# A change to a kernel

A Trainium2 kernel in raw Bass. Each change is traced through the code before it is run; then its result is given, and at the end why.

## The inputs

From the reference program:

~~~python
kernel_name = 'mk_gnn_resnorm_d2_gnn_r8_c6bc2f'
~~~

The reference program's inputs, by name, type and shape:

~~~text
x: float32 [6250, 128]
src: int32 [100000]
dst: int32 [100000]
edge_attr_32: float32 [100000, 32]
edge_weight1: float32 [100000, 1]
node_vec1: float32 [6250, 1]
L0_gnn_W: float32 [128, 128]
L0_gnn_b: float32 [128]
L1_gnn_w_src: float32 [128, 128]
L1_gnn_b_src: float32 [128]
L1_gnn_w_dst: float32 [128, 128]
L1_gnn_fc_w1: float32 [32, 64]
L1_gnn_fc_b1: float32 [64]
L1_gnn_fc_w2: float32 [64, 64]
L1_gnn_fc_b2: float32 [64]
L1_gnn_fc_w3: float32 [64, 128]
L1_gnn_fc_b3: float32 [128]
L1_gnn_w_sep: float32 [128, 256]
L1_gnn_b_sep: float32 [256]
L1_gnn_alpha_dot: float32 [1, 8, 16]
L1_gnn_w_proj: float32 [128, 128]
L1_gnn_b_proj: float32 [128]
~~~

## The kernel

This version passes the check below. Parts that the changes do not touch are left out, as marked.

~~~python
import numpy as np
from contextlib import ExitStack
N_NODES, N_EDGES, C = 6250, 100000, 128
P = 128
NB = (N_NODES + P - 1) // P
NP = NB * P
GE = 512
TPG = GE // P
NG = (N_EDGES + GE - 1) // GE
EP = NG * GE
NT = EP // P
# ... lines 12 to 17 stand in the diff
CB = 7
NCH = NB // CB
CC = CB * P
H, K = 8, 16
# ... lines 22 to 30 stand in the diff
    f32, bf16, i32 = mybir.dt.float32, mybir.dt.bfloat16, mybir.dt.int32
    ALU, ACT, AX = mybir.AluOpType, mybir.ActivationFunctionType, mybir.AxisListType
    ds = bass.ds
    g_tab = nc.dram_tensor("g_tab", [NP, C], f32, kind="Internal").ap()
    ms_tab = nc.dram_tensor("ms_tab", [NP, C], f32, kind="Internal").ap()
# ... lines 36 to 38 left out
    sbuf = lambda name, shape, dt, st=top: st.enter_context(nc.sbuf_tensor(name, shape, dt))
    sem = lambda name: top.enter_context(nc.semaphore(name))
    with top:
        acc = sbuf("acc", [P, 2, NW], f32)
        g_nodes = acc[:, 1, 0:NP].rearrange("p (b c) -> p b c", c=C)
# ... lines 44 to 49 stand in the diff
        win_f = sbuf("win_f", [P, NG + 2], f32)
        last_f = sbuf("last_f", [P, NG], f32)
# ... lines 52 to 58 stand in the diff
        ident = sbuf("ident", [P, P], f32)
        dis = sbuf("dis", [P, NB], f32)
        slot_first = sbuf("slot_first", [P, 2, NG], f32)
        slot_prev = sbuf("slot_prev", [P, 2, NG], f32)
# ... lines 63 to 66 left out
        onehot = sbuf("onehot", [P, 2, TPG, WIN], f32)
# ... lines 68 to 76 left out
        w_proj = sbuf("w_proj", [P, C], f32)
        b_gcn, b_src, b_proj = (sbuf(n, [P, C], f32) for n in ("b_gcn", "b_src", "b_proj"))
# ... lines 79 to 95 stand in the diff
            h1 = sbuf("h1", [P, 2 * P], f32, st)
# ... lines 97 to 114 stand in the diff
            md_lz = sbuf("md_lz", [P, 2, C], bf16, st)
            hotT = sbuf("hotT", [P, 2, GE], bf16, st)
            msg = sbuf("msg", [P, 2, GE], f32, st)
            pre = sbuf("pre", [P, 2, GE], f32, st)
# ... lines 119 to 125 stand in the diff
            seg_max = sbuf("seg_max", [GPS * H, GE], f32, st)
            shifted = sbuf("shifted", [GPS * H, GE], f32, st)
            p_row = sbuf("p_row", [GPS * H, GE], f32, st)
            p_edge = sbuf("p_edge", [P, TPG, GPS, H], f32, st)
        ps = top.enter_context(nc.psum_tensor("psum", [P, 8, 512], f32))
        psflat = ps[:].rearrange("p b n -> p (b n)")
# ... lines 132 to 137 left out
        s_hot = sem("s_degree_onehots")
# ... lines 139 to 141 left out
        s_gtab = sem("s_g_table_stored")
# ... lines 143 to 146 left out
        s_hot1, s_sum1, s_acc1 = sem("s_onehot1"), sem("s_sum1"), sem("s_acc1")
        s_l1, s_a1, s_l2, s_a2, s_l3, s_rad = (sem(n) for n in (
            "s_mlp1", "s_silu1", "s_mlp2", "s_silu2", "s_mlp3", "s_radial"))
        s_stage, s_t1, s_xin, s_x1, s_t2, s_x1T, s_mm, s_mso, s_mdo, s_mdp, s_x1c = (sem(n) for n in (
            "s_staged", "s_sums_turned", "s_x_chunk", "s_x1_chunk", "s_x1_turned", "s_x1T",
            "s_tables_product", "s_ms_ready", "s_md_ready", "s_md_parts", "s_x1_kept"))
        s_mst, s_mdt, s_padded = sem("s_ms_table_stored"), sem("s_md_table_stored"), sem("s_md_table_padded")
        s_zero = sem("s_acc_zeroed")
        s_ln1, s_ln2 = sem("s_ln_variance"), sem("s_ln_sqrt")
        s_g2 = [sem(f"s_pass2_rows_{j}") for j in range(2)]
        s_dst2, s_md2, s_rad2 = ([sem(f"s_{n}_loaded_{j}") for j in range(2)] for n in ("dst_row", "md_rows", "radial"))
        s_hotT, s_x, s_m, s_sepa, s_sepv, s_pre, s_held, s_u, s_sc = (sem(n) for n in (
            "s_hotT", "s_msg_sum", "s_msg", "s_alpha", "s_value", "s_pre", "s_held", "s_act", "s_scores"))
        s_v, s_agg, s_accd = sem("s_weighted"), sem("s_aggregated"), sem("s_accumulated")
        s_seg, s_sccopy, s_turn, s_shift, s_exp, s_back, s_p = (sem(n) for n in (
            "s_segment_rows", "s_scores_copied", "s_scores_turned", "s_shifted", "s_exp", "s_p_turned", "s_p"))
# ... lines 163 to 170 stand in the diff
        bcast = lambda ap, n: ap.partition_broadcast(n)
        loads = [
# ... lines 173 to 176 left out
            (w_alpha[:], a["w_alpha"]), (w_value[:], a["w_value"]), (w_proj[:], a["w_proj"]),
            (b_gcn[:], a["b_gcn"].partition_broadcast(P)), (b_src[:], a["b_src"].partition_broadcast(P)),
# ... lines 179 to 184 stand in the diff
        placed += [(w2_bd[FC * t:FC * t + FC, FC * t:FC * t + FC], a["fc_w2"]) for t in range(2)]
        placed += [(a_dot[K * h:K * h + K, h:h + 1], a["alpha_dot"][K * h:K * h + K, :]) for h in range(H)]
        N_IN = 16 * (len(loads) + len(placed))
        def node_rows(tab, c):
            return tab[0:NP, :].rearrange("(b p) c -> p b c", p=P)[:, ds(c * CB, CB), :]
# ... lines 190 to 201 stand in the diff
                    for j in range(2):
                        step(b, pair * 2 + j, pair, j, *parts)
# ... lines 204 to 218 left out
        def _(sp):
# ... lines 220 to 247 left out
                    load_ea(q * 2 + (j + 2), j)
            for j in range(2):
# ... lines 250 to 262 stand in the diff
            for j in range(2):
                sp.wait_ge(s_st1[j], 16 * (NG // 2))
            def load_dst(g, j):
                sp.dma_start(dst_row[:, j, :], a["dst_row"][:, ds(g * GE, GE)].partition_broadcast(P)).then_inc(s_dst2[j], 16)
# ... lines 267 to 302 left out
            sp.wait_ge(s_shift, NSB - 1)
            seg_load(NSB - 1)
            with sp.Fori(2, PPS - 1) as k:
                for j in range(2):
                    next_loads(k * 2 + (j + (NSB - 1) * GPS), j)
# ... lines 308 to 325 stand in the diff
            def gathers(tab, sems, used, copies_before):
                R = len(sems)
                def copy_list(g, n):
                    nc.gpsimd.tensor_copy(idx[:, n * TPG:(n + 1) * TPG], src_i[:, ds(g * TPG, TPG)]).then_inc(s_idx, 1)
# ... lines 330 to 349 left out
                with pool.Fori(1, NG // 4) as i:
                    step(i, False)
# ... lines 352 to 376 stand in the diff
            pool.wait_ge(s_idx, NG + 1)
            gathers(ms_tab, s_g2, s_x, NG + 1)
            pool.wait_ge(s_accd, NG)
            nc.gpsimd.memset(expand[:], 0.0).then_inc(s_p_own, 1)
            pool.wait_ge(s_p_own, 2)
# ... lines 382 to 387 stand in the diff
            pe.wait_ge(s_w0, 16)
            def xw(c, first):
# ... lines 390 to 392 left out
                for i in range(CB):
                    last = mm(psflat[:, i * P:i * P + P], xT[:, i * P:i * P + P], w_gcn[:], start=True, stop=True)
                last.then_inc(s_xw, 1)
            xw(0, True)
            with pe.Fori(1, NCH) as c:
                xw(c, False)
# ... lines 399 to 405 stand in the diff
            deg(1, 1, False, False)
            with pe.Fori(1, DEG_STEPS // 2 - 1) as q:
# ... lines 408 to 420 left out
            def group1(i, n, first):
# ... lines 422 to 437 left out
                for t in range(TPG):
                    last = mm(ps[:, 0, 0:WIN], gath[:, n, t, :], onehot[:, j, t, :], start=t == 0, stop=t == TPG - 1)
                last.then_inc(s_sum1, 1)
            for n in range(4):
                group1(0, n, True)
            with pe.Fori(1, NG // 4) as i:
# ... lines 444 to 464 stand in the diff
                pe.wait_ge(s_hotT, g + 1)
                mm(ps[:, j, :], md_hm[:, j, :], hotT[:, j, :], start=True, stop=False)
                mm(ps[:, j, :], md_lz[:, j, :], hotT[:, j, :], start=False, stop=False)
                for t in range(TPG):
                    last = mm(ps[:, j, t * P:t * P + P], gath[:, j, t, :], ident[:], is_transpose=True, start=False, stop=t == TPG - 1)
                last.then_inc(s_x, 1)
            def sep_of(g, j):
# ... lines 472 to 475 left out
                for t in range(TPG):
                    last = mm(ps[:, 3, t * P:t * P + P], msg[:, j, t * P:t * P + P], w_value[:], start=True, stop=True)
                last.then_inc(s_sepv, 1)
            def score_of(g, k, j):
                pe.wait_ge(s_u, g + 1)
                for t in range(TPG):
                    last = mm(ps[:, 4, ds(k * (TPG * H) + t * H, H)], act_a[:, j, t * P:t * P + P], a_dot[:],
                              start=True, stop=True)
                last.then_inc(s_sc, 1)
            def agg_of(g, j):
                pe.wait_ge(s_v, g + 1)
                wait_past(pe, s_accd, g)
# ... lines 488 to 494 stand in the diff
                g = b * GPS + k
# ... lines 496 to 505 left out
                if sm == 1:
                    pe.wait_ge(s_sccopy, b)
                    for t in range(TPG):
                        last = nc.tensor.transpose(ps[0:GPS * H, 6, t * P:t * P + P], scores[:, t, :], ident[:])
                    last.then_inc(s_turn, 1)
                if sm == 2:
                    pe.wait_ge(s_exp, b)
# ... lines 513 to 530 stand in the diff
            with act.Fori(0, NCH) as c:
                act.wait_ge(s_xw, c + 1)
                nc.scalar.copy(g_nodes[:, ds(c * CB, CB), :].rearrange("p b c -> p (b c)"), psflat[:, 0:CC]).then_inc(s_xw_copied, 1)
            act.wait_ge(s_deg, DEG_STEPS)
            af(dis[:], ps[:, 7, 0:NB], ACT.Sqrt, bias=1.0).then_inc(s_sqrt, 1)
            def group1(q, j, first):
# ... lines 537 to 544 left out
                af(h2[:], ps[:, 2, 0:2 * P], ACT.Silu, bias=b2_2[:]).then_inc(s_a2, 1)
            for j in range(2):
                group1(0, j, True)
# ... lines 548 to 575 stand in the diff
                wait_past(act, s_accd, g)
# ... lines 577 to 579 left out
                nc.scalar.copy(acc[:, :, ds(w + 1, WIN - 1)], sums[:, :, 1:WIN]).then_inc(s_accd, 1)
# ... lines 581 to 597 left out
            act.wait_ge(s_zero, 1)
            all_steps4(act, step4)
            for n in range(3):
# ... lines 601 to 610 stand in the diff
            tt, ts, stt = V.tensor_tensor, V.tensor_scalar, V.scalar_tensor_tensor
            own = [0]
            def chain(ins):
                own[0] += 1
                ins.then_inc(s_v_own, 1)
# ... lines 616 to 634 stand in the diff
# ... lines 635 to 638 left out
            dve.wait_ge(s_xw_copied, NCH)
            tt(g_nodes, g_nodes, dis[:].unsqueeze(2).broadcast_to([P, NB, C]), ALU.mult).then_inc(s_g, 1)
# ... lines 641 to 644 left out
            V.memset(dst_rel[:, NT:], 0.0)
            V.tensor_copy(dst_rel[:, 0:NT], dst_i[:])
            ts(b_alpha_half[:], b_alpha[:], 0.5, None, ALU.mult)
            ts(a_dot[:], a_dot[:], 0.4, None, ALU.mult)
            chain(V.memset(neg_edge[:], -BIG))
            chain(ts(part_w[0:WIN, :], part_f[0:WIN, :], 0.0, None, ALU.add))
            chain(ts(part_w[WIN:P, :], part_f[WIN:P, :], float(WIN), None, ALU.subtract))
            ts(win_iota[:], win_f[:], part_w[:], None, ALU.add)
# ... lines 653 to 658 left out
            def radial(g, q, j):
# ... lines 660 to 663 left out
                stt(halves(mrad[:, j, :]), ps[:, 3:5, 0:2 * P], b3[:], halves(ea_row[:, j, :]), ALU.add, ALU.mult).then_inc(s_rad, 1)
            def group1(q, j, first):
                g = q * 2 + j
                if not (first and j == 0):
# ... lines 668 to 679 stand in the diff
            with dve.Fori(2, NG // 2) as q:
# ... lines 681 to 728 stand in the diff
            def hotT_of(g, q, j):
                dve.wait_ge(s_dst2[j], q * 16 + 16)
                ts(hotT[:, j, :], dst_row[:, j, :], win_iota[:, ds(g, 1)], None, ALU.is_equal).then_inc(s_hotT, 1)
            def values_of(g, place, j):
                dve.wait_ge(s_held, g + 1)
# ... lines 734 to 740 stand in the diff
                dve.wait_ge(s_seg, b * 16 + 16)
                inner = neg_edge[:, 1:GE]
                tt(inner, seg_row[:, 1:GE], seg_row[:, 0:GE - 1], ALU.not_equal).then_inc(s_sm, 1)
                dve.wait_ge(s_sm, b * 4 + 1)
                ts(inner, inner, -BIG, None, ALU.mult).then_inc(s_sm, 1)
# ... lines 746 to 755 left out
            def step4(b, k, pair, j, x, sep, sc, val, sm):
# ... lines 757 to 774 left out
                if sm == 1:
                    dve.wait_ge(s_sc, b * GPS)
                    V.tensor_copy(scores[:].rearrange("p t (g h) -> p g t h", g=GPS),
                                  ps[:, 4, 0:GPS * TPG * H].rearrange("p (g t h) -> p g t h", g=GPS, t=TPG)).then_inc(s_sccopy, 1)
# ... lines 779 to 782 left out
# ... lines 783 to 789 stand in the diff
            V.memset(chained, 0.0)
# ... lines 791 to 796 stand in the diff
            chain(tt(cont[:, n1], win_f[:, n1], last_f[:, n0], ALU.is_equal))
# ... lines 798 to 820 left out
            chain(ts(tmp, fresh, 1.0, -1.0, ALU.subtract, ALU.mult))
# ... lines 822 to 858 stand in the diff
# ... lines 859 to 863 left out
    src = np.concatenate([v["src"].astype(np.int32), np.zeros(pad, np.int32)])
    dst = np.concatenate([v["dst"].astype(np.int32), np.full(pad, NP - 1, np.int32)])
# ... lines 866 to 892 left out
~~~

## The check

Each version is built for the chip and then run in the instruction-level simulator with its race detector on. The run must end, and the outputs must be finite and agree with the reference within bounds. A version can fail by a data race, a semaphore race, a deadlock, NaN or inf, wrong values, a read of memory that it has not written, or a refusal by the build. The simulator fills memory that was never written with NaN and refuses most reads of bytes that still belong to an earlier tile.

## Change 1, to the kernel above

~~~diff
--- before.py
+++ after.py
@@ -12,6 +12,7 @@
 NSB, GPS = 14, 14
 PPS = GPS // 2
 WB = 7
+WB_ACT, WB_DVE, WB_POOL = 11, 9, 8
 WIN = 64
 HOLD, LAG = 16, 17
 NW = NP + WIN
@@ -22,9 +23,12 @@
 RAD, FC = 32, 64
 DEG_T = 14
 DEG_STEPS = NT // DEG_T
+HALF = NP // (NG // 2)
+DP = NP * 8 // P
 BIG = 1.0e30
 LN_EPS = 1e-5
-assert NSB * GPS == NG and NCH * CB == NB and DEG_STEPS * DEG_T == NT
+assert NSB * GPS == NG and NCH * CB == NB and DEG_STEPS * DEG_T == NT and HALF * (NG // 2) == NP and C % HALF == 0
+assert (WB_ACT + WB_DVE + WB_POOL) * WB == NG and DP * P == NP * 8
 def build(nc, a, out):
     import concourse.bass as bass
     from concourse import mybir
@@ -44,6 +48,7 @@
         x1_nodes = sbuf("x1_nodes", [P, NB, C], f32)
         hold = sbuf("hold", [P, HOLD, GE], f32)
         gcn_acc = hold[:].rearrange("p a b -> p (a b)")[:, 0:NW]
+        ratio8 = hold[:].rearrange("p a b -> p (a b)")
         src_i = sbuf("src_i", [P, NT + TPG], i32)
         dst_rel = sbuf("dst_rel", [P, NT + 2 * TPG], f32)
         win_i = sbuf("win_i", [P, NG + 2], i32)
@@ -52,7 +57,6 @@
         win_iota = sbuf("win_iota", [P, NG + 2], f32)
         iota_i = sbuf("iota_i", [P, P], i32)
         iota_f = sbuf("iota_f", [P, P], f32)
-        iota_b = sbuf("iota_b", [P, P], bf16)
         part_i = sbuf("part_i", [P, 1], i32)
         part_f = sbuf("part_f", [P, 1], f32)
         part_w = sbuf("part_w", [P, 1], f32)
@@ -79,17 +83,21 @@
         b1_2, b2_2, b3, b_alpha, b_alpha_half, b_value = (sbuf(n, [P, 1], f32) for n in (
             "b1_2", "b2_2", "b3", "b_alpha", "b_alpha_half", "b_value"))
         neg_edge = sbuf("neg_edge", [GPS * H, GE + 1], f32)
-        small = sbuf("small", [P, 64], f32)
+        h_to_hv = sbuf("h_to_hv", [H, P], f32)
+        bv_to_hv = sbuf("bv_to_hv", [H, P], f32)
+        hv_to_h = sbuf("hv_to_h", [P, H], f32)
+        ones_row = sbuf("ones_row", [1, P], f32)
         marks = sbuf("marks", [P, 4], f32)
         zeros = sbuf("zeros", [WIN, 3, C], bf16)
         with ExitStack() as st:
             dst_i = sbuf("dst_i", [P, NT], i32, st)
             lo_i, hi_i = (sbuf(n, [P, NT], i32, st) for n in ("lo_i", "hi_i"))
-            lo_f = sbuf("lo_f", [P, NT], f32, st)
+            lo_b = sbuf("lo_b", [P, NT], bf16, st)
+            iota_rep = sbuf("iota_rep", [P, P, DEG_T], bf16, st)
             hi_b = sbuf("hi_b", [P, NT], bf16, st)
             last_i = sbuf("last_i", [P, NG], i32, st)
-            lo_hot = sbuf("lo_hot", [P, 2, DEG_T, P], bf16, st)
-            hi_hot = sbuf("hi_hot", [P, 2, DEG_T, NB], bf16, st)
+            lo_hot = sbuf("lo_hot", [P, 2, P, DEG_T], bf16, st)
+            hi_hot = sbuf("hi_hot", [P, 2, NB, DEG_T], bf16, st)
             xT = sbuf("xT", [P, CC], f32, st)
             attr = sbuf("attr", [P, 2, P], f32, st)
             ea_row = sbuf("ea_row", [P, 2, GE], f32, st)
@@ -97,18 +105,24 @@
             h2 = sbuf("h2", [P, 2 * P], f32, st)
         with ExitStack() as st:
             stage = sbuf("stage", [P, CC], f32, st)
-            x_chunk = sbuf("x_chunk", [P, CB, C], f32, st)
             y = sbuf("y", [P, CB, C], f32, st)
-            y2 = sbuf("y2", [P, CB, C], f32, st)
-            xc = sbuf("xc", [P, CB, C], f32, st)
-            x1T = sbuf("x1T", [P, CC], f32, st)
-            ms_out = sbuf("ms_out", [P, CB, C], f32, st)
-            md_out = sbuf("md_out", [P, CB, C], f32, st)
-            md_parts = sbuf("md_parts", [P, CB, 3, C], bf16, st)
-            expand = sbuf("expand", [GPS * H, GPS, P], f32, st)
-            mrg = [sbuf(f"merge_{n}", [P, NG], f32, st) for n in range(12)]
-            mrg2 = sbuf("mrg2", [P, 2, NG], f32, st)
-            totals = sbuf("totals", [P, 2, NG], f32, st)
+            bn = sbuf("bn", [P, CB, 6], f32, st)
+            mean_var = sbuf("mean_var", [P, CB, 2], f32, st)
+            std, rstd, shift = (sbuf(n, [P, CB], f32, st) for n in ("std", "rstd", "shift"))
+            with ExitStack() as st3:
+                xc = sbuf("xc", [P, CB, C], f32, st3)
+                x1T = sbuf("x1T", [P, CC], f32, st3)
+                ms_out = sbuf("ms_out", [P, 2, CB, C], f32, st3)
+                md_rest = sbuf("md_rest", [P, CB, C], f32, st3)
+                md_parts = sbuf("md_parts", [P, 2, CB, 3, C], bf16, st3)
+            with ExitStack() as st5:
+                scaled = sbuf("scaled", [P, CC], f32, st5)
+                out_c = sbuf("out_c", [P, 2, CB, C], f32, st5)
+                expand = sbuf("expand", [GPS * H, GPS, P], f32, st5)
+                mrg = [sbuf(f"merge_{n}", [P, NG], f32, st5) for n in range(12)]
+                mrg2 = sbuf("mrg2", [P, 2, NG], f32, st5)
+                totals = sbuf("totals", [P, 2, NG], f32, st5)
+                den_p = sbuf("den_p", [P, 3, DP], f32, st5)
         with ExitStack() as st:
             dst_row = sbuf("dst_row", [P, 2, GE], i32, st)
             md_hm = sbuf("md_hm", [P, 2, C], bf16, st)
@@ -119,7 +133,7 @@
             tanh = sbuf("tanh", [P, 2, GE], f32, st)
             act_a = sbuf("act_a", [P, 2, GE], f32, st)
             wval = sbuf("wval", [P, 2, GE], f32, st)
-            wts = sbuf("wts", [P, 2, GE], f32, st)
+            wts = sbuf("wts", [P, 2, TPG, H], f32, st)
             scores = sbuf("scores", [P, TPG, GPS * H], f32, st)
             seg_row = sbuf("seg_row", [GPS * H, GE], i32, st)
             fwd = sbuf("fwd", [GPS * H, GE], f32, st)
@@ -163,8 +177,12 @@
         s_mx, s_mxe, s_me, s_tot, s_wb = (sem(n) for n in (
             "s_max_product", "s_merge_shift", "s_merge_exp", "s_totals", "s_written_back"))
         s_o, s_pr, s_y, s_out = sem("s_o"), sem("s_projected"), sem("s_y_ready"), sem("s_out_stored")
-        s_sm, s_maxes, s_ln_own, s_v_own2 = (sem(n) for n in ("s_softmax_steps", "s_group_maxima", "s_norm_steps", "s_chunk_steps"))
+        s_sm, s_maxes = sem("s_softmax_steps"), sem("s_group_maxima")
+        s_stats_seen = sem("s_stats_seen")
         s_slot, s_part = sem("s_slot_seen_free"), sem("s_part_steps")
+        s_norm, s_ln3, s_ysum, s_hi, s_mid, s_mdr, s_packed, s_inv, s_unpacked, s_spread, s_scaled, s_totals = (sem(n) for n in (
+            "s_norm_steps", "s_ln_scales", "s_y_summed", "s_md_high_part", "s_md_middle_part", "s_md_rest", "s_weights_packed",
+            "s_weights_inverted", "s_weights_unpacked", "s_weights_spread", "s_scaled", "s_totals_ready"))
         s_v_own, s_a_own, s_p_own = sem("s_vector_own"), sem("s_scalar_own"), sem("s_pool_own")
         block = top.enter_context(nc.Block())
         N_IN = 0
@@ -179,6 +197,7 @@
             (b_proj[:], a["b_proj"].partition_broadcast(P)),
             (b1_2[0:FC, :], a["fc_b1"]), (b1_2[FC:2 * FC, :], a["fc_b1"]),
             (b2_2[0:FC, :], a["fc_b2"]), (b2_2[FC:2 * FC, :], a["fc_b2"]),
+            (bv_to_hv[:], a["b_value"].rearrange("p o -> o p").broadcast_to([H, P])), (x1_nodes[:], a["xN"].rearrange("(b p) c -> p b c", p=P)),
             (b3[:], a["fc_b3"]), (b_alpha[:], a["b_alpha"]), (b_value[:], a["b_value"]),
         ]
         placed = [(w1_bd[RAD * t:RAD * t + RAD, t % 2, FC * (t // 2):FC * (t // 2) + FC], a["fc_w1"]) for t in range(4)]
@@ -190,12 +209,11 @@
         def wait_past(eng, sem_, n):
             if not (isinstance(n, int) and n <= 0):
                 eng.wait_ge(sem_, n)
-        def write_back(eng, copy, half):
-            with eng.Fori(0, NG // 2 // WB) as i:
+        def write_back(eng, copy, first, end):
+            with eng.Fori(first, end) as i:
+                at = [eng.value_load(win_i[0:1, ds(i * WB + n, 1)], min_val=0, max_val=NP - 1) for n in range(WB)]
                 for n in range(WB):
-                    s = i * WB + (half * (NG // 2) + n)
-                    w = eng.value_load(win_i[0:1, ds(s, 1)], min_val=0, max_val=NP - 1)
-                    copy(acc[:, :, ds(w, 1)], totals[:, :, ds(s, 1)])
+                    copy(acc[:, :, ds(at[n], 1)], totals[:, :, ds(i * WB + n, 1)])
         def all_steps4(eng, step):
             def pairs(b, first, end, *parts):
                 with eng.Fori(first, end) as pair:
@@ -250,13 +268,11 @@
                 store1(NG - 2 + j, j)
             sp.dma_start(md_tab[NP:NW], zeros[:]).then_inc(s_padded, 16)
             with sp.Fori(0, NCH) as c:
-                sp.wait_ge(s_stage, c + 1)
-                sp.dma_start(x_chunk[:], node_rows(a["xN"], c)).then_inc(s_xin, 16)
                 sp.wait_ge(s_mso, c + 1)
-                sp.dma_start(node_rows(ms_tab, c), ms_out[:]).then_inc(s_mst, 16)
+                sp.dma_start(node_rows(ms_tab, c), ms_out[:, ds(c % 2, 1)].rearrange("p o b c -> p (o b) c")).then_inc(s_mst, 16)
                 sp.wait_ge(s_mdp, c + 1)
                 sp.dma_start(md_tab[0:NP].rearrange("(b p) n c -> p b (n c)", p=P)[:, ds(c * CB, CB), :],
-                             md_parts[:].rearrange("p b n c -> p b (n c)")).then_inc(s_mdt, 16)
+                             md_parts[:, ds(c % 2, 1)].rearrange("p o b n c -> p (o b) (n c)")).then_inc(s_mdt, 16)
             sp.wait_ge(s_mst, 16 * NCH)
             sp.wait_ge(s_mdt, 16 * NCH)
             sp.wait_ge(s_padded, 16)
@@ -308,18 +324,31 @@
             for j in range(2):
                 sp.wait_ge(s_hotT, NG - 1 + j)
                 load_dst(NG + j, j)
+            packed = lambda ap: ap.rearrange("h (i n) -> h i n", n=DP)
+            sp.wait_ge(s_wb, 3)
+            sp.dma_start(den_p[:, 0, :], packed(acc[0:H, 1, 0:NP])).then_inc(s_packed, 16)
+            sp.wait_ge(s_inv, 1)
+            sp.dma_start(packed(acc[0:H, 1, 0:NP]), den_p[:, 1, :]).then_inc(s_unpacked, 16)
+            sp.dma_start(packed(ratio8[0:H, 0:NP]), den_p[:, 2, :]).then_inc(s_unpacked, 16)
             with sp.Fori(0, NCH) as c:
                 sp.wait_ge(s_y, c + 1)
-                sp.dma_start(node_rows(out, c), xc[:]).then_inc(s_out, 16)
+                sp.dma_start(node_rows(out, c), out_c[:, ds(c % 2, 1)].rearrange("p o b c -> p (o b) c")).then_inc(s_out, 16)
             sp.wait_ge(s_out, 16 * NCH)
         @block.gpsimd
         def _(pool):
             for m in (w1_bd, w2_bd, a_dot, ident, marks):
+                nc.gpsimd.memset(m[:], 0.0)
+            nc.gpsimd.memset(ones_row[:], 1.0)
+            for m in (h_to_hv, hv_to_h):
                 last = nc.gpsimd.memset(m[:], 0.0)
             last.then_inc(s_p_own, 1)
             pool.wait_ge(s_p_own, 1)
             nc.gpsimd.affine_select(out=ident[:], in_=ident[:], compare_op=ALU.not_equal, fill=1.0, base=0,
                                     pattern=[[-1, P]], channel_multiplier=1)
+            nc.gpsimd.affine_select(out=h_to_hv[:].rearrange("p (h v) -> p h v", h=H), in_=h_to_hv[:].rearrange("p (h v) -> p h v", h=H),
+                                    compare_op=ALU.not_equal, fill=1.0, base=0, pattern=[[-1, H], [0, K]], channel_multiplier=1)
+            nc.gpsimd.affine_select(out=hv_to_h[:], in_=hv_to_h[:], compare_op=ALU.not_equal, fill=1.0, base=0,
+                                    pattern=[[-K, H]], channel_multiplier=1)
             nc.gpsimd.memset(zeros[:], 0.0)
             nc.gpsimd.iota(iota_i[:], pattern=[[1, P]], base=0, channel_multiplier=0)
             nc.gpsimd.iota(part_i[:], pattern=[[0, 1]], base=0, channel_multiplier=1).then_inc(s_const, 1)
@@ -352,25 +381,23 @@
             pool.wait_ge(s_in, N_IN)
             pool.wait_ge(s_gtab, 16)
             gathers(g_tab, s_g1, s_sum1, 0)
-            def parts(c, first):
-                pool.wait_ge(s_mdo, c + 1)
-                if not first:
-                    pool.wait_ge(s_mdt, c * 16)
+            def keep(c):
+                pool.wait_ge(s_x1, c + 1)
                 pool.sem_inc(s_slot, 1)
-                for n in range(3):
-                    ins = nc.gpsimd.tensor_copy(md_parts[:, :, n], md_out[:])
-                    if n == 2:
-                        ins.then_inc(s_mdp, 1)
-                        break
-                    ins.then_inc(s_part, 1)
-                    pool.wait_ge(s_part, c * 4 + (2 * n + 1))
-                    pool.sem_inc(s_slot, 1)
-                    nc.gpsimd.tensor_tensor(md_out[:], md_out[:], md_parts[:, :, n], ALU.subtract).then_inc(s_part, 1)
-                    pool.wait_ge(s_part, c * 4 + (2 * n + 2))
-                    pool.sem_inc(s_slot, 1)
-            parts(0, True)
+                nc.gpsimd.tensor_copy(x1_nodes[:, ds(c * CB, CB), :], xc[:]).then_inc(s_x1c, 1)
+            def last_part(c):
+                pool.wait_ge(s_mid, c + 1)
+                pool.sem_inc(s_slot, 1)
+                parts = lambda n: md_parts[:, ds(c % 2, 1), :, n].rearrange("p o b c -> p (o b) c")
+                nc.gpsimd.tensor_tensor(md_rest[:], md_rest[:], parts(1), ALU.subtract).then_inc(s_part, 1)
+                pool.wait_ge(s_part, c + 1)
+                pool.sem_inc(s_slot, 1)
+                nc.gpsimd.tensor_copy(parts(2), md_rest[:]).then_inc(s_mdp, 1)
+            keep(0)
             with pool.Fori(1, NCH) as c:
-                parts(c, False)
+                keep(c)
+                last_part(c - 1)
+            last_part(NCH - 1)
             pool.wait_ge(s_mst, 16 * NCH)
             for j in range(4):
                 pool.wait_ge(s_g1[j], 4 * TPG * NG)
@@ -382,6 +409,9 @@
             nc.gpsimd.affine_select(out=expand[:].rearrange("p g (h v) -> p g h v", h=H), in_=expand[:].rearrange("p g (h v) -> p g h v", h=H),
                                     compare_op=ALU.not_equal, fill=1.0, base=0,
                                     pattern=[[-H, GPS], [-1, H], [0, K]], channel_multiplier=1).then_inc(s_const, 1)
+            pool.wait_ge(s_tot, 1)
+            write_back(pool, nc.gpsimd.tensor_copy, WB_ACT + WB_DVE, WB_ACT + WB_DVE + WB_POOL)
+            nc.gpsimd.tensor_copy(marks[:, 2:3], marks[:, 3:4]).then_inc(s_wb, 1)
         @block.tensor
         def _(pe):
             mm = nc.tensor.matmul
@@ -399,7 +429,7 @@
             def deg(s, j, first, final):
                 pe.wait_ge(s_hot, s + 1)
                 for i in range(DEG_T):
-                    last = mm(ps[:, 7, 0:NB], lo_hot[:, j, i, :], hi_hot[:, j, i, :],
+                    last = mm(ps[:, 7, 0:NB], lo_hot[:, j, :, i], hi_hot[:, j, :, i],
                               start=first and i == 0, stop=final and i == DEG_T - 1)
                 last.then_inc(s_deg, 1)
             deg(0, 0, True, False)
@@ -444,21 +474,29 @@
                 for n in range(4):
                     group1(i, n, False)
             l3(NG - 1)
-            with pe.Fori(0, NCH) as c:
+            def turn_sums(c):
                 pe.wait_ge(s_stage, c + 1)
+                wait_past(pe, s_ysum, c)
                 for i in range(CB):
                     last = nc.tensor.transpose(psflat[:, i * P:i * P + P], stage[:, i * P:i * P + P], ident[:])
                 last.then_inc(s_t1, 1)
+            def tables(c):
                 pe.wait_ge(s_x1, c + 1)
                 for i in range(CB):
                     last = nc.tensor.transpose(psflat[:, 1024 + i * P:1024 + i * P + P], xc[:, i, :], ident[:])
                 last.then_inc(s_t2, 1)
                 pe.wait_ge(s_x1T, c + 1)
+                wait_past(pe, s_mdr, c)
                 for i in range(CB):
                     for n in range(2):
                         o = 2048 + 1024 * n + i * P
                         last = mm(psflat[:, o:o + P], x1T[:, i * P:i * P + P], w_sd[:, n * C:(n + 1) * C], start=True, stop=True)
                 last.then_inc(s_mm, 1)
+            turn_sums(0)
+            with pe.Fori(1, NCH) as c:
+                turn_sums(c)
+                tables(c - 1)
+            tables(NCH - 1)
             def x_of(g, q, j):
                 pe.wait_ge(s_g2[j], q * (16 * TPG) + 16 * TPG)
                 pe.wait_ge(s_md2[j], q * 32 + 32)
@@ -488,7 +526,7 @@
                 for t in range(TPG):
                     mm(ps[:, 5, 0:WIN], wval[:, j, t * P:t * P + P], onehot[:, j, t, :], start=t == 0, stop=t == TPG - 1)
                 for t in range(TPG):
-                    last = mm(ps[:, 5, WIN:2 * WIN], wts[:, j, t * P:t * P + P], onehot[:, j, t, :],
+                    last = mm(ps[0:H, 5, WIN:2 * WIN], wts[:, j, t, :], onehot[:, j, t, :],
                               start=t == 0, stop=t == TPG - 1)
                 last.then_inc(s_agg, 1)
             def step4(b, k, pair, j, x, sep, sc, val, sm):
@@ -513,18 +551,40 @@
                     for t in range(TPG):
                         last = nc.tensor.transpose(ps[:, 6, t * GPS * H:(t + 1) * GPS * H], p_row[:, t * P:t * P + P], ident[0:GPS * H, 0:GPS * H])
                     last.then_inc(s_back, 1)
-            pe.wait_ge(s_mso, NCH)
+            pe.wait_ge(s_zero, 1)
             all_steps4(pe, step4)
             pe.wait_ge(s_const, 2)
             for n, src in enumerate((max_first, max_last)):
                 for g in range(GPS):
                     last = mm(ps[:, n, g * NSB:(g + 1) * NSB], expand[:, g, :], src[:], start=True, stop=True)
             last.then_inc(s_mx, 1)
-            with pe.Fori(0, NCH) as c:
+            pe.wait_ge(s_accd, NG)
+            for n, src in enumerate((slot_first, slot_prev)):
+                last = mm(ps[:, 2, n * NG:(n + 1) * NG], h_to_hv[:], src[0:H, 1, :], start=True, stop=True)
+            last.then_inc(s_mx, 1)
+            pe.wait_ge(s_totals, 1)
+            mm(ps[0:H, 3, 0:NG], hv_to_h[:], totals[:, 1, :], start=True, stop=True).then_inc(s_mx, 1)
+            def spread(c):
+                wait_past(pe, s_o, c)
+                for n, (mat, src) in enumerate(((h_to_hv, acc[0:H, 1, :]), (bv_to_hv, ratio8[0:H, :]))):
+                    for o in range(0, CC, 512):
+                        w = min(512, CC - o)
+                        last = mm(psflat[:, 1024 * n + o:1024 * n + o + w], mat[:], src[:, ds(c * CC + o, w)], start=True, stop=True)
+                last.then_inc(s_spread, 1)
+            def project(c):
                 pe.wait_ge(s_o, c + 1)
+                wait_past(pe, s_ysum, c + NCH)
                 for i in range(CB):
-                    last = mm(psflat[:, 1024 + i * P:1024 + i * P + P], stage[:, i * P:i * P + P], w_proj[:], start=True, stop=True)
+                    o = 2048 + i * P
+                    mm(psflat[:, o:o + P], ones_row[:], b_proj[0:1, :], start=True, stop=False)
+                    last = mm(psflat[:, o:o + P], stage[:, i * P:i * P + P], w_proj[:], start=False, stop=True)
                 last.then_inc(s_pr, 1)
+            pe.wait_ge(s_unpacked, 32)
+            spread(0)
+            with pe.Fori(1, NCH) as c:
+                spread(c)
+                project(c - 1)
+            project(NCH - 1)
         @block.scalar
         def _(act):
             af = nc.scalar.activation
@@ -548,28 +608,46 @@
             with act.Fori(1, NG // 2) as q:
                 for j in range(2):
                     group1(q, j, False)
-            def ln_sqrt(n):
-                act.wait_ge(s_ln1, n)
-                nc.scalar.sqrt(small[:, 8:8 + CB], small[:, 0:CB]).then_inc(s_ln2, 1)
+            def normalise(n, dst, sem_):
+                act.wait_ge(s_ln1, n + 1)
+                nc.scalar.sqrt(std[:], rstd[:]).then_inc(s_ln2, 1)
+                act.wait_ge(s_ln3, n + 1)
+                for i in range(CB):
+                    last = af(dst(i), y[:, i, :], ACT.Identity, bias=shift[:, i:i + 1], scale=rstd[:, i:i + 1])
+                last.then_inc(sem_, 1)
             act.wait_ge(s_acc1, NG)
-            def chunk3(c, first):
-                if not first:
-                    act.wait_ge(s_x1, c)
+            def norm3(c):
+                wait_past(act, s_t1, c)
                 nc.scalar.copy(stage[:], gcn_acc[:, ds(c * CC, CC)]).then_inc(s_stage, 1)
-                ln_sqrt(c + 1)
+            def norm3b(c):
+                wait_past(act, s_x1c, c)
+                wait_past(act, s_t2, c)
+                normalise(c, lambda i: xc[:, i, :], s_x1)
+            def tables_x1T(c):
                 act.wait_ge(s_t2, c + 1)
-                if not first:
-                    act.wait_ge(s_mm, c)
+                wait_past(act, s_mm, c)
                 nc.scalar.copy(x1T[:], psflat[:, 1024:1024 + CC]).then_inc(s_x1T, 1)
-                act.wait_ge(s_x1, c + 1)
-                nc.scalar.copy(x1_nodes[:, ds(c * CB, CB), :], xc[:]).then_inc(s_x1c, 1)
+            def tables_parts(c, early):
+                parts = lambda n: md_parts[:, ds(c % 2, 1), :, n].rearrange("p o b c -> p (o b) c")
                 act.wait_ge(s_mm, c + 1)
-                if not first:
-                    act.wait_ge(s_mdp, c)
-                nc.scalar.copy(md_out[:], psflat[:, 3072:3072 + CC].rearrange("p (b c) -> p b c", c=C)).then_inc(s_mdo, 1)
-            chunk3(0, True)
-            with act.Fori(1, NCH) as c:
+                if not early:
+                    act.wait_ge(s_mdt, (c - 1) * 16)
+                nc.scalar.copy(parts(0), psflat[:, 3072:3072 + CC].rearrange("p (b c) -> p b c", c=C)).then_inc(s_hi, 1)
+                act.wait_ge(s_mdr, c + 1)
+                nc.scalar.copy(parts(1), md_rest[:]).then_inc(s_mid, 1)
+            norm3(0)
+            norm3b(0)
+            def chunk3(c, early):
+                norm3(c)
+                tables_x1T(c - 1)
+                norm3b(c)
+                tables_parts(c - 1, early)
+            for c in (1, 2):
+                chunk3(c, True)
+            with act.Fori(3, NCH) as c:
                 chunk3(c, False)
+            tables_x1T(NCH - 1)
+            tables_parts(NCH - 1, False)
             def accumulate(g):
                 w = act.value_load(win_i[0:1, ds(g, 1)], min_val=0, max_val=NP - 1)
                 act.wait_ge(s_agg, g + 1)
@@ -601,10 +679,16 @@
                 act.wait_ge(s_mxe, n + 1)
                 af(mrg[9 + n][:], mrg[9 + n][:], ACT.Exp).then_inc(s_me, 1)
             act.wait_ge(s_tot, 1)
-            write_back(act, nc.scalar.copy, 1)
-            nc.scalar.copy(marks[:, 2:3], marks[:, 3:4]).then_inc(s_wb, 1)
-            with act.Fori(0, NCH) as c:
-                ln_sqrt(c + (NCH + 1))
+            write_back(act, nc.scalar.copy, 0, WB_ACT)
+            nc.scalar.copy(marks[:, 0:1], marks[:, 3:4]).then_inc(s_wb, 1)
+            def norm5(c, early):
+                if not early:
+                    act.wait_ge(s_out, (c - 1) * 16)
+                normalise(c + NCH, lambda i: out_c[:, ds(c % 2, 1), i, :], s_y)
+            for c in range(2):
+                norm5(c, True)
+            with act.Fori(2, NCH) as c:
+                norm5(c, False)
         @block.vector
         def _(dve):
             V = nc.vector
@@ -616,19 +700,18 @@
                 dve.wait_ge(s_v_own, own[0])
             dve.wait_ge(s_const, 1)
             dve.wait_ge(s_in0, 16)
-            V.tensor_copy(iota_b[:], iota_i[:])
+            V.tensor_copy(iota_rep[:], iota_i[:].unsqueeze(2).broadcast_to([P, P, DEG_T]))
             V.tensor_copy(iota_f[:], iota_i[:])
             ts(lo_i[:], dst_i[:], P - 1, None, ALU.bitwise_and)
             chain(ts(hi_i[:], dst_i[:], 7, None, ALU.arith_shift_right))
             V.tensor_copy(hi_b[:], hi_i[:])
-            chain(V.tensor_copy(lo_f[:], lo_i[:]))
+            chain(V.tensor_copy(lo_b[:], lo_i[:]))
             def hots(s, j, first):
                 if not first:
                     dve.wait_ge(s_deg, s - 1)
-                for i in range(DEG_T):
-                    ts(lo_hot[:, j, i, :], iota_b[:], lo_f[:, ds(s * DEG_T + i, 1)], None, ALU.is_equal)
-                tt(hi_hot[:, j], iota_b[:, 0:NB].unsqueeze(1).broadcast_to([P, DEG_T, NB]),
-                   hi_b[:, ds(s * DEG_T, DEG_T)].unsqueeze(2).broadcast_to([P, DEG_T, NB]), ALU.is_equal).then_inc(s_hot, 1)
+                tiles = lambda z, n: z[:, ds(s * DEG_T, DEG_T)].unsqueeze(1).broadcast_to([P, n, DEG_T])
+                tt(lo_hot[:, j], iota_rep[:], tiles(lo_b, P), ALU.is_equal)
+                tt(hi_hot[:, j], iota_rep[:, 0:NB], tiles(hi_b, NB), ALU.is_equal).then_inc(s_hot, 1)
             for j in range(2):
                 hots(j, j, True)
             with dve.Fori(1, DEG_STEPS // 2) as q:
@@ -668,12 +751,26 @@
                     radial(g - 1, q - 1 + j, 1 - j)
                 w = dve.value_load(win_i[0:1, ds(g, 1)], min_val=0, max_val=NP - 1)
                 wait_past(dve, s_acc1, g)
+                prepare(q, j)
                 dve.wait_ge(s_sum1, g + 1)
                 window = gcn_acc[:, ds(w, WIN)]
                 tt(window, window, ps[:, 0, 0:WIN], ALU.add).then_inc(s_acc1, 1)
                 make_onehot(g + 2, j).then_inc(s_hot1, 1)
             for j in range(2):
                 make_onehot(j, j).then_inc(s_hot1, 1)
+            def clear(q):
+                V.tensor_copy(acc[:, :, ds(q * HALF, HALF)], marks[:, 3:4].unsqueeze(2).broadcast_to([P, 2, HALF]))
+            def prepare(q, j):
+                cols = lambda z, n: z[:, ds(n * HALF, HALF)]
+                x1_flat = x1_nodes[:].rearrange("p b c -> p (b c)")
+                if j == 0:
+                    bias = b_gcn[:, ds(q % (C // HALF) * HALF, HALF)]
+                    tt(cols(x1_flat, q), cols(x1_flat, q), bias, ALU.add)
+                    if not (isinstance(q, int) and q == 0):
+                        clear(q - 1)
+                else:
+                    stt(cols(x1_flat, q), cols(acc[:, 1, :], q), dis[:, ds(q // (C // HALF), 1)], cols(x1_flat, q), ALU.mult, ALU.add)
+            dve.wait_ge(s_gtab, 16)
             for q in range(2):
                 for j in range(2):
                     group1(q, j, q == 0)
@@ -681,48 +778,55 @@
                 for j in range(2):
                     group1(q, j, False)
             radial(NG - 1, NG // 2 - 1, 1)
-            stat = small[:, 16:16 + CB]
-            s_lo = s_ln_own
-            def layer_norm(base, n, res):
-                V.tensor_reduce(stat, y[:], AX.X, ALU.add).then_inc(s_lo, 1)
-                dve.wait_ge(s_lo, base + 1)
-                ts(stat, stat, 1.0 / C, None, ALU.mult).then_inc(s_lo, 1)
-                dve.wait_ge(s_lo, base + 2)
-                tt(y[:], y[:], stat.unsqueeze(2).broadcast_to([P, CB, C]), ALU.subtract).then_inc(s_lo, 1)
-                dve.wait_ge(s_lo, base + 3)
-                tt(y2[:], y[:], y[:], ALU.mult).then_inc(s_lo, 1)
-                dve.wait_ge(s_lo, base + 4)
-                V.tensor_reduce(small[:, 0:CB], y2[:], AX.X, ALU.add).then_inc(s_lo, 1)
-                dve.wait_ge(s_lo, base + 5)
-                ts(small[:, 0:CB], small[:, 0:CB], 1.0 / C, LN_EPS, ALU.mult, ALU.add).then_inc(s_ln1, 1)
+            dve.wait_ge(s_acc1, NG)
+            V.memset(acc[:, :, NP - HALF:NW], 0.0)
+            def statistics(n):
+                dve.wait_ge(s_norm, n * 4 + 1)
+                for i in range(CB):
+                    last = V.bn_stats(bn[:, i, :], y[:, i, :])
+                last.then_inc(s_norm, 1)
+                dve.wait_ge(s_norm, n * 4 + 2)
+                dve.sem_inc(s_stats_seen, 1)
+                for i in range(CB):
+                    last = V.bn_aggr(mean_var[:, i, :], bn[:, i, :])
+                last.then_inc(s_norm, 1)
+                dve.wait_ge(s_norm, n * 4 + 3)
+                ts(rstd[:], mean_var[:, :, 1], LN_EPS, None, ALU.add).then_inc(s_ln1, 1)
+            def scales(n):
                 dve.wait_ge(s_ln2, n + 1)
-                V.reciprocal(small[:, 24:24 + CB], small[:, 8:8 + CB]).then_inc(s_lo, 1)
-                dve.wait_ge(s_lo, base + 6)
-                return tt(res, y[:], small[:, 24:24 + CB].unsqueeze(2).broadcast_to([P, CB, C]), ALU.mult)
-            def chunk3(c, first):
-                base = c * 9
+                V.reciprocal(rstd[:], std[:]).then_inc(s_norm, 1)
+                dve.wait_ge(s_norm, n * 4 + 4)
+                stt(shift[:], mean_var[:, :, 0], -1.0, rstd[:], ALU.mult, ALU.mult).then_inc(s_ln3, 1)
+            def norm3(c):
                 dve.wait_ge(s_t1, c + 1)
-                tt(y[:], psflat[:, 0:CC].rearrange("p (b c) -> p b c", c=C), g_nodes[:, ds(c * CB, CB), :], ALU.add).then_inc(s_lo, 1)
-                dve.wait_ge(s_lo, base + 1)
-                tt(y[:], y[:], dis[:, ds(c * CB, CB)].unsqueeze(2).broadcast_to([P, CB, C]), ALU.mult).then_inc(s_lo, 1)
-                dve.wait_ge(s_xin, c * 16 + 16)
-                tt(x_chunk[:], x_chunk[:], b_gcn[:].unsqueeze(1).broadcast_to([P, CB, C]), ALU.add).then_inc(s_lo, 1)
-                dve.wait_ge(s_lo, base + 3)
-                tt(y[:], y[:], x_chunk[:], ALU.add).then_inc(s_v_own2, 1)
-                dve.wait_ge(s_v_own2, c + 1)
-                if not first:
-                    dve.wait_ge(s_x1c, c)
-                    dve.wait_ge(s_t2, c)
-                layer_norm(base + 3, c, xc[:]).then_inc(s_x1, 1)
+                wait_past(dve, s_x1, c)
+                for i in range(CB):
+                    last = stt(y[:, i, :], psflat[:, i * P:i * P + P], dis[:, ds(c * CB + i, 1)],
+                               x1_nodes[:, ds(c * CB + i, 1), :].rearrange("p o c -> p (o c)"), ALU.mult, ALU.add)
+                last.then_inc(s_norm, 1)
+                dve.wait_ge(s_norm, c * 4 + 1)
+                V.tensor_copy(marks[:, 1:2], marks[:, 3:4]).then_inc(s_ysum, 1)
+                statistics(c)
+                scales(c)
+            def tables3(c, early):
                 dve.wait_ge(s_mm, c + 1)
-                if not first:
-                    dve.wait_ge(s_mst, c * 16)
-                tt(ms_out[:], psflat[:, 2048:2048 + CC].rearrange("p (b c) -> p b c", c=C),
+                if not early:
+                    dve.wait_ge(s_mst, (c - 1) * 16)
+                tt(ms_out[:, ds(c % 2, 1)].rearrange("p o b c -> p (o b) c"), psflat[:, 2048:2048 + CC].rearrange("p (b c) -> p b c", c=C),
                    b_src[:].unsqueeze(1).broadcast_to([P, CB, C]), ALU.add).then_inc(s_mso, 1)
-            chunk3(0, True)
-            with dve.Fori(1, NCH) as c:
-                chunk3(c, False)
-            V.memset(acc[:], 0.0).then_inc(s_zero, 1)
+                dve.wait_ge(s_hi, c + 1)
+                wait_past(dve, s_mdp, c)
+                tt(md_rest[:], psflat[:, 3072:3072 + CC].rearrange("p (b c) -> p b c", c=C),
+                   md_parts[:, ds(c % 2, 1), :, 0].rearrange("p o b c -> p (o b) c"), ALU.subtract).then_inc(s_mdr, 1)
+            norm3(0)
+            for c in (1, 2):
+                norm3(c)
+                tables3(c - 1, True)
+            with dve.Fori(3, NCH) as c:
+                norm3(c)
+                tables3(c - 1, False)
+            tables3(NCH - 1, False)
+            V.memset(ps[:, 5, WIN:2 * WIN], 0.0).then_inc(s_zero, 1)
             dve.wait_ge(s_mdt, 16 * NCH)
             dve.wait_ge(s_mst, 16 * NCH)
             V.memset(md_lz[WIN:P], 0.0)
@@ -734,7 +838,7 @@
                 wait_past(dve, s_agg, g - 1)
                 make_onehot(g, j)
                 weights = p_edge[:, :, ds(place, 1), :].rearrange("p t o h -> p t (o h)").unsqueeze(3).broadcast_to([P, TPG, H, K])
-                V.tensor_copy(wts[:, j, :].rearrange("p (t h v) -> p t h v", t=TPG, h=H), weights)
+                V.tensor_copy(wts[:, j], p_edge[:, :, ds(place, 1), :].rearrange("p t o h -> p t (o h)"))
                 tt(wval[:, j, :].rearrange("p (t h v) -> p t h v", t=TPG, h=H),
                    hold[:, ds(g % HOLD, 1), :].rearrange("p o (t h v) -> p (o t) h v", t=TPG, h=H), weights, ALU.mult).then_inc(s_v, 1)
             def maxima_of(b):
@@ -783,7 +887,7 @@
             all_steps4(dve, step4)
             cont, single, chained, fresh, m_f, m_l, m_tot, tmp, m_lt, e_first, e_last, e_chain = (m[:] for m in mrg)
             dve.wait_ge(s_accd, NG)
-            dve.wait_ge(s_mx, 1)
+            dve.wait_ge(s_mx, 2)
             n1 = slice(1, NG)
             n0 = slice(0, NG - 1)
             V.memset(cont, 0.0)
@@ -791,6 +895,8 @@
             V.memset(m_lt, -BIG)
             V.memset(e_last, 0.0)
             chain(V.memset(e_chain, 0.0))
+            V.tensor_copy(slot_first[:, 1, :], ps[:, 2, 0:NG])
+            V.tensor_copy(slot_prev[:, 1, :], ps[:, 2, NG:2 * NG])
             V.tensor_copy(m_f.rearrange("p (b g) -> p g b", g=GPS), ps[:, 0, 0:NG].rearrange("p (g b) -> p g b", b=NSB))
             V.tensor_copy(m_l.rearrange("p (b g) -> p g b", g=GPS), ps[:, 1, 0:NG].rearrange("p (g b) -> p g b", b=NSB))
             tt(single, win_f[:, 0:NG], last_f[:], ALU.is_equal)
@@ -822,37 +928,39 @@
             for n in range(2):
                 chain(tt(mrg2[:, n, :], totals[:, n, :], tmp, ALU.mult))
                 chain(V.tensor_tensor_scan(totals[:, n, ::-1], fresh[:, ::-1], mrg2[:, n, ::-1], 0.0, ALU.mult, ALU.add))
-            V.memset(marks[:, 0:1], 0.0).then_inc(s_tot, 1)
+            V.memset(fresh[:, 0:1], 0.0).then_inc(s_totals, 1)
+            dve.wait_ge(s_mx, 3)
+            V.tensor_copy(totals[0:H, 1, :], ps[0:H, 3, 0:NG]).then_inc(s_tot, 1)
             dve.wait_ge(s_tot, 1)
-            write_back(dve, V.tensor_copy, 0)
-            V.tensor_copy(marks[:, 1:2], marks[:, 0:1]).then_inc(s_wb, 1)
-            dve.wait_ge(s_wb, 2)
-            def chunk5(c, first):
-                base = c * 11 + 9 * NCH
-                lo = c * CC
-                num, den = acc[:, 0, ds(lo, CC)], acc[:, 1, ds(lo, CC)]
-                if not first:
-                    dve.wait_ge(s_pr, c)
-                    dve.wait_ge(s_y, c)
-                t0, t1 = y2[:].rearrange("p b c -> p (b c)"), y[:].rearrange("p b c -> p (b c)")
-                stt(t0, den, b_value[:], num, ALU.mult, ALU.add).then_inc(s_lo, 1)
-                ts(t1, den, 1e-16, None, ALU.add).then_inc(s_lo, 1)
-                dve.wait_ge(s_lo, base + 2)
-                V.reciprocal(t1, t1).then_inc(s_lo, 1)
-                dve.wait_ge(s_lo, base + 3)
-                tt(stage[:], t0, t1, ALU.mult).then_inc(s_o, 1)
+            write_back(dve, V.tensor_copy, WB_ACT, WB_ACT + WB_DVE)
+            V.tensor_copy(marks[:, 1:2], marks[:, 3:4]).then_inc(s_wb, 1)
+            dve.wait_ge(s_packed, 16)
+            chain(ts(den_p[:, 2, :], den_p[:, 0, :], 1e-16, None, ALU.add))
+            chain(V.reciprocal(den_p[:, 1, :], den_p[:, 2, :]))
+            tt(den_p[:, 2, :], den_p[:, 0, :], den_p[:, 1, :], ALU.mult).then_inc(s_inv, 1)
+            def weigh5(c):
+                dve.wait_ge(s_spread, c + 1)
+                tt(scaled[:], psflat[:, 0:CC], acc[:, 0, ds(c * CC, CC)], ALU.mult).then_inc(s_scaled, 1)
+            def add5(c):
+                wait_past(dve, s_pr, c)
+                dve.wait_ge(s_scaled, c + 1)
+                tt(stage[:], psflat[:, 1024:1024 + CC], scaled[:], ALU.add).then_inc(s_o, 1)
+            def norm5(c):
                 dve.wait_ge(s_pr, c + 1)
-                dve.wait_ge(s_o, c + 1)
-                tt(y[:], psflat[:, 1024:1024 + CC].rearrange("p (b c) -> p b c", c=C), x1_nodes[:, ds(c * CB, CB), :], ALU.add).then_inc(s_lo, 1)
-                dve.wait_ge(s_lo, base + 4)
-                tt(y[:], y[:], b_proj[:].unsqueeze(1).broadcast_to([P, CB, C]), ALU.add).then_inc(s_lo, 1)
-                dve.wait_ge(s_lo, base + 5)
-                if not first:
-                    dve.wait_ge(s_out, c * 16)
-                layer_norm(base + 5, c + NCH, xc[:]).then_inc(s_y, 1)
-            chunk5(0, True)
+                wait_past(dve, s_y, c)
+                tt(y[:], psflat[:, 2048:2048 + CC].rearrange("p (b c) -> p b c", c=C), x1_nodes[:, ds(c * CB, CB), :], ALU.add).then_inc(s_norm, 1)
+                dve.wait_ge(s_norm, c * 4 + (NCH * 4 + 1))
+                V.tensor_copy(marks[:, 1:2], marks[:, 3:4]).then_inc(s_ysum, 1)
+                statistics(c + NCH)
+            weigh5(0)
+            add5(0)
             with dve.Fori(1, NCH) as c:
-                chunk5(c, False)
+                weigh5(c)
+                norm5(c - 1)
+                add5(c)
+                scales(c + (NCH - 1))
+            norm5(NCH - 1)
+            scales(2 * NCH - 1)
 def kernel(**inputs):
     import concourse.bacc as bacc
     from concourse import mybir
~~~

### Trace

1. Diff inventory.
 - Constants: WB_ACT/DVE/POOL = 11/9/8, HALF, DP, and asserts.
 - SBUF: `ratio8` view of `hold`; `iota_b` replaced by `iota_rep`; new `h_to_hv`, `bv_to_hv`, `hv_to_h`, `ones_row`; `lo_b`; transposed one-hot layouts; stage 3 and 5 buffers split into `st3`/`st5`, with two slots for `ms_out`, `md_parts`, `out_c`; `wts` shrinks to [P,2,TPG,H].
 - Loads: `bv_to_hv` and all of `x1_nodes` join `loads`.
 - `write_back` is split over three engines.
 - SP: two-slot stores, and packing DMAs for the denominator.
 - Pool: masks, `keep`, `last_part`, a write-back share.
 - PE: strided one-hots, pipelined tables, 8-row weight sums, `spread`, `project`.
 - ACT and DVE: new norm through `bn_stats`, `prepare`/`clear`, new chunks 3 and 5.

2. Constants. NB=49, NP=6272, NG=196, NT=784, CC=896. HALF = 6272/98 = 64 and 128%64=0. DP = 392 and 392*128 = 50176 = 6272*8. (11+9+8)*7 = 196. The asserts hold. `N_IN` is computed from list lengths, so the two added loads are counted.

3. Degree one-hots. `lo_hot[:, j, :, i]` is a [P,128] bf16 operand with step 14; `hi_hot[:, j, :, i]` is [P,49]. Low values are at most 127 and high ones at most 48, exact in bf16. `iota_rep` is written before the first `chain`, whose wait covers it. Product unchanged.

4. `prepare` and `clear`. `dve.wait_ge(s_gtab, 16)` precedes them, so the store of `g_nodes` has finished reading. For q=0, j=0, bias columns 0:64 are added to `x1_nodes`; j=1 adds `g*dis[:,0]`. For q=97, the block is 97//2=48 and the bias offset is 64. Between j=0 and j=1 stands `wait_past(dve, s_acc1, g)`, whose increment follows the bias add on the same queue. `clear(q-1)` runs one q later, after the wait on the `s_acc1` increment behind the reader. The last clear is q=96, and `V.memset(acc[:, :, NP - HALF:NW], 0.0)` covers 6208:6336 after `s_acc1` reaches 196. All of `acc` is zero.

5. Stage 3 order. PE does `turn_sums(0)`, then `turn_sums(c)`, `tables(c-1)`. ACT c=1: `norm3(1)` needs `s_t1`≥1; `tables_x1T(0)` needs `s_t2`≥1, which PE gives after `s_stage`=2, `s_ysum`=1 and `s_x1`=1; all exist. `norm3b(1)` needs `s_ln1`=2 from DVE `norm3(1)`, which needs `s_t1`=2 and `s_x1`=1. `tables_parts(0)` needs `s_mm`=1, then `s_mdr`=1 from `tables3(0)`, which needs `s_hi`=1, just sent. Pool `last_part(0)` follows `keep(1)`, which needs `s_x1`=2. A middle trip, c=3, repeats these with each count two higher and adds waits that c=1 lacks, such as `s_mdt`≥16 on ACT and `s_mst`≥16 on DVE. The last trip leaves `tables(6)`, `tables_parts(6)` and `last_part(6)` to the epilogues. No cycle. Banks 0-1 are guarded by `s_ysum`, 2-3 by `s_x1T`, 4-7 by `s_mdr`.

6. Do the two-slot stores keep their counts exact? `tables3(2)` waits `s_mst`≥16 before refilling slot 0. SP issues store 0 at `s_mso`=1 and store 1 at `s_mso`=2, with no completion wait between; DVE sends `s_mso`=2 from the early `tables3(1)`. Both stores can be in flight on one semaphore. The Trainium skill's DMA page states that such a count can be filled partly by the later DMA's engines, so 16 does not prove store 0 has landed. The same shape stands for `s_mdt` and `s_out`. This is a hardware-level hazard. Whether the detector flags it depends on how it models two DMAs of one queue, so it stays a possible C, with slot reuse as the data side.

7. Norm arithmetic. `s_norm` rises four per chunk: sum, stats, aggregate, reciprocal. Stage 5 starts at 28, and `c * 4 + (NCH * 4 + 1)` gives 29 for c=0. `rstd` first holds var+eps, ACT takes the root into `std`, DVE inverts it, and `shift` = -mean*rstd. `norm5` waits `s_y` before it overwrites `y`. Consistent.

8. Weight sums. `ps[0:H, 5, WIN:2*WIN]` now fills only partitions 0-7. ACT copies all 128 rows of `sums`; the others come from `V.memset(ps[:, 5, WIN:2 * WIN], 0.0)` before `s_zero`, on which PE waits. The wval group is complete before the second group's start clears quadrant 0's bits; the PSUM page says data is left alone. Closed.

9. Merge. PE spreads slot rows by `h_to_hv`. Its affine select puts 1 where p equals h, so the 8-row contraction picks one head for each of 16 columns. Outputs are 392 fp32 columns of bank 2. DVE waits `s_mx`≥2 before overwriting the slots. `hv_to_h` has 1 at p=16h, so plane 1 returns to eight rows; `s_mx`=3 guards that read. `write_back` shares cover slots 0-76, 77-139 and 140-195, and `s_wb`=3 joins them.

10. Packing. `acc[0:H,1,0:NP]` as [8,16,392] goes to 128 rows of `den_p` in flat order h*16+i, with the partition in dim 0 on both sides. DVE makes 1/(den+1e-16) and den/(den+1e-16). Both return, and PE waits `s_unpacked`≥32, a total of two DMAs. Whether the builder accepts unequal shapes of equal size is not visible.

11. What does `spread` compute? The first product is `h_to_hv` with the inverse: out[hv,n] = inv[hv//16, n], correct. The second is `(bv_to_hv, ratio8[0:H, :])`, so out[hv,n] = sum over h of bv_to_hv[h,hv] * ratio[h,n]. The old formula, `stt(t0, den, b_value[:], num, ...)` divided by den, needs b_value[hv] * ratio[hv//16, n] alone. `bv_to_hv` must therefore be zero outside each head's 16 columns.

12. Who masks `bv_to_hv`? Its writer is `(bv_to_hv[:], a["b_value"].rearrange("p o -> o p").broadcast_to([H, P]))`, which puts all 128 biases into every one of eight rows. Pool's affine selects touch `ident`, `h_to_hv`, `hv_to_h` and `expand`; no changed DVE or ACT line names `bv_to_hv`; the unchanged omitted lines predate the name. No mask exists. For a node with edges each ratio is about 1, so the product is about 8*b_value[hv] in place of b_value[hv]. The excess 7*b_value enters `stage`, is projected by `w_proj` and shifts `y` by a vector that varies over channels; the layer norm does not remove it. Nodes without edges have ratio 0 and are unaffected.

13. Rest of stage 5. `project` opens each 128-column group with `ones_row` times `b_proj[0:1]`, then accumulates `stage`; a group closes before the next one starts. `s_ysum` c+7 guards banks 4-5, and `s_o` guards 0-3. `add5(c)` waits `s_pr`≥c after `norm5(c-1)`. No cycle.

14. Weighing. The unmasked `bv_to_hv` gives the wrong sum on every schedule and fails to matter only if `b_value` is zero in the drawn inputs, which is not printed. The shared store semaphores (step 6) are a possible semaphore race that would be met earlier if the detector counts it. The certain fault leads: finite outputs, off by a projected 7*b_value, are the forecast.

Verdict before the run: it gives wrong values (chance of passing: 14 in 100).

### Result

The version failed with a semaphore race.

~~~text
SemaphoreRace: Activation (I-5992) waits for semaphore $146 s_md_table_stored >= 16, which can be met by SP (I-199) (incremented it to 16) and also by SP (I-199) (incremented it to 32): on hardware the wait may pass after either.
~~~

## Trying a fix

Step 6 found this: in `tables_parts(2, False)` the Activation engine wants `s_md_table_stored` at 16, and both unordered SP stores can supply it. `s_mst` and `s_out` share the slip. SP must wait for each store before issuing the next. Step 12's missing mask is mended too.

~~~diff
--- before.py
+++ after.py
@@ -274,4 +274,6 @@
                 sp.dma_start(md_tab[0:NP].rearrange("(b p) n c -> p b (n c)", p=P)[:, ds(c * CB, CB), :],
                              md_parts[:, ds(c % 2, 1)].rearrange("p o b n c -> p (o b) (n c)")).then_inc(s_mdt, 16)
+                sp.wait_ge(s_mst, c * 16 + 16)
+                sp.wait_ge(s_mdt, c * 16 + 16)
             sp.wait_ge(s_mst, 16 * NCH)
             sp.wait_ge(s_mdt, 16 * NCH)
@@ -334,4 +336,5 @@
                 sp.wait_ge(s_y, c + 1)
                 sp.dma_start(node_rows(out, c), out_c[:, ds(c % 2, 1)].rearrange("p o b c -> p (o b) c")).then_inc(s_out, 16)
+                sp.wait_ge(s_out, c * 16 + 16)
             sp.wait_ge(s_out, 16 * NCH)
         @block.gpsimd
@@ -730,4 +733,5 @@
             ts(b_alpha_half[:], b_alpha[:], 0.5, None, ALU.mult)
             ts(a_dot[:], a_dot[:], 0.4, None, ALU.mult)
+            tt(bv_to_hv[:], bv_to_hv[:], h_to_hv[:], ALU.mult)
             chain(V.memset(neg_edge[:], -BIG))
             chain(ts(part_w[0:WIN, :], part_f[0:WIN, :], 0.0, None, ALU.add))
~~~

Each later increment now follows SP's wait for all earlier ones, so no reuse wait can be met by a later store. The new waits concern only stores already issued, so they add no cycle, and the two slots remain. The mask keeps one head per column; its `s_in` wait likely stands in the left-out lines that also guard `a_dot`. A race in the new stage 5, or a refused packing DMA, may still be hidden. Chance of passing: 62 in 100.

The patched version failed with a data race.

~~~text
RaceCondition: Single-core race (core 0)
WRITE(psum) without proper synchronization with prior op READ(psum) which is DVE instruction #1206, but this WRITE is only synchronized with DVE instructions through #1205.
Prior Instruction I-4717 : DVE TensorTensor wait:S[s_ms_table_stored]>=80 out=[dt.float32@ms_out_set:[[1792, 128], [1, 896]]] in=[dt.float32@psum_set+2048:[[4096, 128], [1, 896]], dt.float32@b_src_set:[[128, 128], [0, 7], [1, 128]]] op=AluOpType.add  update:S[s_ms_ready]++1
Current Instruction I-4721 : DVE Memset out=[dt.float32@psum_set+2624:[[4096, 128], [1, 64]]] mode=Const constant=0  update:S[s_acc_zeroed]++1
~~~

### A second try, on top of the first

The store race is no longer reported; a fault behind it now shows. The prior instruction I-4717, DVE #1206, is the `ms_out` add of `tables3(NCH - 1, False)`: its wait is 80, five stores, and it reads 896 PSUM columns from 2048, up to 2943. The current one, I-4721, is `V.memset(ps[:, 5, WIN:2 * WIN], 0.0)`, whose 64 columns start at 5 * 512 + 64 = 2624, inside that read. DVE's waits before the memset prove its own instructions only through #1205. Queue order is not counted as completion. The change set this off by adding that memset and moving PE's `s_mso` wait to `s_zero`. The repair must prove the last add complete: it is the seventh increment of `s_mso`, so DVE waits for NCH. The waits on `s_mdt` and `s_mst` stand after the memset, too late for it.

~~~diff
--- before.py
+++ after.py
@@ -831,4 +831,5 @@
                 tables3(c - 1, False)
             tables3(NCH - 1, False)
+            dve.wait_ge(s_mso, NCH)
             V.memset(ps[:, 5, WIN:2 * WIN], 0.0).then_inc(s_zero, 1)
             dve.wait_ge(s_mdt, 16 * NCH)
~~~

`s_mso` rises once per chunk, so 7 is reached only by the add that reads bank 5. It is issued earlier on the same queue, so the wait cannot deadlock. The following `md_rest` subtraction reads from column 3072, outside the memset. PE still starts after `s_zero`. Stages 4 and 5 have not been shown to run: a race there, an edge of the three write-back shares, or the packing DMAs could still fail. Chance of passing: 62 in 100.

The patched version passed the check.

The run confirms the `s_mso` wait as the cure for the second race; no chip ran the patched version. That wait answers the detector. The memset overwrites what an earlier instruction of the same in-order queue reads, with the `md_rest` subtraction between them, and no harm to a chip without the wait has been shown. The stores keep two slots, but two stores on one semaphore no longer overlap: each `ms_out` store also waits for the preceding `md_parts` store, more order than its semaphore needs. The `bv_to_hv` mask, its `s_in` wait a guess at left-out lines, was not tested alone. "moving PE's `s_mso` wait to `s_zero`" had no part: both accesses are DVE's.

## Why change 1 failed

The rule is in the Trainium skill's DMA page: two DMAs in flight on one semaphore can fill each other's count. Before the change each buffer had one slot, and its refill waited for the store before, through `dve.wait_ge(s_mst, c * 16)`, `pool.wait_ge(s_mdt, c * 16)` and `dve.wait_ge(s_out, c * 16)`, so SP was never released with a store still in flight on that semaphore.

A chip can be harmed: some engines of store 0 may still be reading slot 0 when ACT writes `parts(0)` of chunk 2, which would corrupt `md_tab`. How often is not run.

The second fault has its own rule: the detector takes a DVE instruction as finished only through an increment that has been waited for or an explicit drain, so an overwrite of PSUM that an earlier DVE instruction reads needs a wait or an explicit drain. In the old kernel DVE's clear at that place was `V.memset(acc[:], 0.0)`, which touches no PSUM.

The trace in hindsight. Step 14 went wrong. Step 6 had found the pair of stores, the refill after 16 and the `s_mdt` twin, then left it at "Whether the detector flags it depends on how it models two DMAs of one queue". The check itself lists semaphore races and runs the detector, and the DMA page says completion is not FIFO per issuing engine. SP's loop prints no completion wait between stores. Stage 3 also precedes any comparison of outputs, so a wrong value cannot be met first.

Steps 11 and 12 named another fault, the unmasked `bv_to_hv`. No run reached the outputs without the mask, so its effect on the check is not shown; the patched version has the mask.

Step 8 was closed too soon. It did not ask whether the last `tables3` read of `psflat[:, 2048:2048 + CC]`, which spans bank 5, was complete before the memset there. The first try failed on exactly this, and the patched version, which adds only `dve.wait_ge(s_mso, NCH)` to it, passed.

To carry over. When stores gain a second slot, give each slot its own semaphore, or check that store c is issued only after store c-1 has landed or after the wait that counts store c-1. The order may come from a wait of the issuer or through another engine, as it did before the change. With neither, a wait for an intermediate multiple of 16 is ambiguous. A race met mid-kernel outranks a wrong value seen only at the output. For a new overwrite, look for a read of the same bytes that no wait has shown finished, even on the same engine.
